# A change to a kernel

A Trainium2 kernel in raw Bass. Each change is traced through the code before it is run; then its result is given, and at the end why.

## The inputs

From the reference program:

~~~python
kernel_name = 'mk_lm_tower_d1_tok_ids768_r4_e3adf7'
~~~

The reference program's inputs, by name, type and shape:

~~~text
x: int32 [32, 128]
itok_BS_0_4999: int32 [32, 128]
mask_BS_i0_1: int32 [32, 128]
pos_BS: int32 [32, 128]
L0_tok_word_table: float32 [30522, 192]
L0_tok_domain_table: float32 [1250, 128]
L0_tok_pos_table: float32 [128, 192]
L0_tok_type_table: float32 [2, 192]
L0_tok_proj_w: float32 [192, 128]
L0_tok_proj_b: float32 [192]
L0_tok_ln_gamma: float32 [192]
L0_tok_ln_beta: float32 [192]
L0_attn_Wqr: float32 [192, 192]
L0_attn_Wqi: float32 [192, 192]
L0_attn_Wkr: float32 [192, 192]
L0_attn_Wki: float32 [192, 192]
L0_attn_Wv: float32 [192, 192]
L0_ffn_ln1_w: float32 [192]
L0_ffn_ln1_b: float32 [192]
L0_ffn_ln2_w: float32 [192]
L0_ffn_ln2_b: float32 [192]
L0_ffn_attn_qkv_w: float32 [192, 576]
L0_ffn_attn_qkv_b: float32 [576]
L0_ffn_attn_proj_w: float32 [192, 192]
L0_ffn_attn_proj_b: float32 [192]
L0_ffn_w_g: float32 [192, 8]
L0_ffn_exp_fc_w: float32 [8, 192, 768]
L0_ffn_exp_fc_b: float32 [8, 1, 768]
L0_ffn_exp_proj_w: float32 [8, 768, 192]
L0_ffn_exp_proj_b: float32 [8, 1, 192]
~~~

## The kernel

This version passes the check below. Parts that the changes do not touch are left out, as marked.

~~~python
from contextlib import ExitStack
import concourse.bass as bass
from concourse import mybir
F32 = mybir.dt.float32
F32R = mybir.dt.float32r
BF16 = mybir.dt.bfloat16
I32 = mybir.dt.int32
U32 = mybir.dt.uint32
ALU = mybir.AluOpType
ACT = mybir.ActivationFunctionType
AX = mybir.AxisListType
SEQS, SEQ, HID = 32, 128, 192
REST = HID - 128
TOKENS = SEQS * SEQ
HEADS, HEAD_DIM = 12, 16
GROUP = 4
GROUPS = SEQS // GROUP
BLOCKS = 3
JOBS = GROUP * BLOCKS
EXPERTS, TOPK, FF = 8, 2, 768
FF_CHUNKS = FF // 128
CAP = (TOPK * 5 * TOKENS) // (4 * EXPERTS)
CAP += CAP % 2
SLOTS = EXPERTS * CAP
CAP_TILES = CAP // 128
CHUNKS = [(0, 4), (4, 4), (8, 2)]
MASKED = -1.0e30
WORD_EPS, LN_EPS = 1e-12, 1e-5
PASS_SLOTS = 24
RING = 3
CAUSAL_BACK = list(range(JOBS))
MAGNITUDE_BACK = list(range(JOBS // 2)) + list(range(JOBS, JOBS + JOBS // 2))
def back_turns(slot, at):
    fills = [("probT", at.index(slot))] if slot in at else []
    return fills + [("ctx", s) for s in range(GROUP) if slot == at[3 * s + 2] + 2]
def back_fills_magnitude(slot):
    return back_turns(slot, MAGNITUDE_BACK)
def back_fills_causal(slot):
    fills = back_turns(slot, CAUSAL_BACK)
    for s in range(GROUP):
        fills += [("ctxT", s)] if slot == 3 * s + 5 else []
        fills += [("out", s)] if slot == 3 * s + 6 else []
        fills += [("zT", s)] if slot == 3 * s + 9 else []
    fills += [("logits", 0)] if slot == 19 else []
    fills += [("logitsT", 0)] if slot == 20 else []
    return fills
def projections(slot, count):
    return [("proj", k) for k in range(count) if max(0, k - 2) == slot]
def front_fills_magnitude(slot):
    return projections(slot, 9) + ([("value", slot - 19)] if 19 <= slot <= 20 else [])
def front_fills_causal(slot):
    return projections(slot, 6) + ([("value", 2 * (slot - 19) + k) for k in range(2)] if 19 <= slot <= 20 else [])
def prep_fills_embedding(slot):
    fills = [("domT", 0), ("domT", 1)] if slot == 12 else []
    fills += [("embed", 0), ("embed", 1)] if slot == 13 else []
    return fills + prep_fills(slot)
def prep_fills(slot):
    return [("xT", slot - 21)] if 21 <= slot <= 22 else []
class Phase:
    def __init__(self, sem, name, front, back, back_at, prep, values_per_fill):
        self.back_at = back_at
        self.front, self.back, self.prep, self.values_per_fill = front, back, prep, values_per_fill
        self.high_done = sem(f"{name}_high_done")
        self.scores_full = sem(f"{name}_scores_full")
        self.scores_free = sem(f"{name}_scores_free")
        self.max_done = sem(f"{name}_max_done")
        self.neg_max_done = sem(f"{name}_neg_max_done")
        self.exp_done = sem(f"{name}_exp_done")
        self.pv_done = sem(f"{name}_pv_done")
        self.ctx_copied = sem(f"{name}_ctx_copied")
# ... lines 71 to 75 left out
    def named(self, what):
        if what not in self.step:
            self.step[what] = self.sem(f"{self.name}_{what}")
        return self.step[what]
class Turn:
    def __init__(self, first, front=None, back=None, prep=None, loops=1):
        self.front, self.back, self.prep, self.first = front, back, prep, first
        self.by_slot = [[(role, f) for role, some in (("front", front), ("back", back), ("prep", prep)) if some
                         for f in {"front": some[0].front, "back": some[0].back,
                                   "prep": some[0].prep}[role](slot)]
                        for slot in range(PASS_SLOTS)]
        self.fills = sum(len(fills) for fills in self.by_slot)
        self.loops = loops
        assert loops == 1 or self.fills % RING == 0
        self.end = first + self.fills * loops
    def place(self, k, g):
        n = self.first + k
        return n % RING, n // RING + ((g - 1) * (self.fills // RING) if self.loops > 1 else 0)
    def groups(self, g):
        return [some and (some[0], g + some[1]) for some in (self.front, self.back, self.prep)]
    def schedule(self, g):
        shift = {"front": 0, "back": 1, "prep": -1}
        roles = {"front": self.front, "back": self.back, "prep": self.prep}
        by_slot = [[(roles[role][0], g + roles[role][1] + shift[role], f) for role, f in fills]
                   for fills in self.by_slot]
        flat = [f for fills in self.by_slot for _, f in fills]
        places = {f: self.place(k, g) for k, f in enumerate(flat)}
        places["input"] = self.place(-1, g)
        return by_slot, places
def tower_kernel(nc, ids, kinds, word_table, domain_table, pos_table, kind_rows, domain_w, mag_qk, mag_v,
                 causal_qk, causal_qk_b, causal_v, ln_cols, rows, out_w, gate_w, fc_w, fc_b, pj_w, pj_b, out):
    ctx = ExitStack()
    with ctx:
        def sb(name, shape, dt=F32):
            return ctx.enter_context(nc.sbuf_tensor(name, shape, dt))
        def pb(name, shape):
            return ctx.enter_context(nc.psum_tensor(name, shape, F32))
        def sem(name):
            return ctx.enter_context(nc.semaphore(name))
        token_in = nc.dram_tensor("token_in", [TOKENS, 256], F32, kind="Internal").ap()
        token_out = nc.dram_tensor("token_out", [TOPK * TOKENS, HID], F32, kind="Internal").ap()
        ps_scores = pb("ps_scores", [128, 4, 512])
        ps_ctx = pb("ps_ctx", [128, 512])
        ps_ring = pb("ps_ring", [128, RING, 512])
        resid = sb("resid", [128, SEQS, HID])
# ... lines 121 to 127 left out
        half = sb("half", [128, GROUP])
        w_hi = sb("w_hi", [128, 2, 3, 384], F32R)
        w_lo = sb("w_lo", [128, 2, 3, 384], F32R)
        v_hi = sb("v_hi", [128, 2, HID], F32R)
# ... lines 132 to 141 left out
        vals = sb("vals", [128, GROUP, HEADS, 32])
        probs = sb("probs", [128, JOBS, 4, 128])
        row_max = sb("row_max", [128, GROUP, HEADS])
        row_root = sb("row_root", [128, GROUP, HEADS])
# ... lines 146 to 195 left out
        LOW, HIGH = 128, SLOTS // 128
        PAIRS_AT_ONCE, HOT_RING = 4, 3
# ... lines 198 to 219 left out
        mag_last = Turn(mag_loop.end, front=(mag, 0), back=(mag, -1), prep=(cau, -last))
# ... lines 221 to 232 left out
        cau_w_loaded = sem("cau_w_loaded")
        cau_w_high = sem("cau_w_high")
# ... lines 235 to 246 left out
        def raw_weights(m):
            place, n = (raw, 3 * 768) if m == 3 else (work, 2 * 768)
            return (place[:, 0:n].rearrange("p (c m n) -> p c m n", c=2, m=m),
                    place[:, n:n + 2 * HID].rearrange("p (c n) -> p c n", c=2))
# ... lines 251 to 257 left out
        OUT_RING = 5
        slot_y = z_t[:, :, :].rearrange("p c t -> p (c t)")[:, 0:OUT_RING * HID].rearrange(
            "p (t d) -> p t d", t=OUT_RING)
        TAKE_TILES, TAKE_RING = 4, 4
        taken = raw.rearrange("p (r k t d) -> p r k t d", r=TAKE_RING, k=TOPK, t=TAKE_TILES)
        ps_x = [ps_ring[:, 2, :], ps_ctx[:, :]]
        TURNS = [len(range(i, CAP_TILES // 2, 2)) for i in range(2)]
        def turn_place(e, m):
            return m % 2, e * TURNS[m % 2] + m // 2
# ... lines 267 to 292 left out
        FC_RING = 3
# ... lines 294 to 302 left out
        CONST = 13 * 16
        ZERO_FILLS = TOPK * TOKENS // 1024
        WARM = {slot: 4 if slot >= 20 else 2 for slot in range(JOBS + 2, PASS_SLOTS)}
        blk = ctx.enter_context(nc.Block())
        def apart(eng):
            eng.sem_inc(wait_ended, 1)
        @blk.sync
        def _(sp):
            n = 0
            def load(dst, src, done=const_loaded):
                sp.dma_start(dst, src).then_inc(done, 16)
# ... lines 314 to 344 left out
            with sp.Fori(0, GROUPS, 1) as g:
# ... lines 346 to 349 left out
                sp.dma_start(rows_[:, :, HID:256], tiles[:, :, 128:HID]).then_inc(rows_stored, 16)
            sp.wait_ge(cau.pv_done, JOBS * GROUPS + 2)
            for e in range(EXPERTS):
                sp.dma_start(pj_bias[:, e, :], pj_b[e:e + 1, :].to_broadcast([128, HID])).then_inc(bias_loaded, 16)
# ... lines 354 to 376 left out
        def _(pool):
# ... lines 378 to 400 left out
            def power(n, src, dst, eps, p, name, base):
                k = p.named(name + "_eps")
                gp.tensor_scalar(dst, src, eps, None, ALU.add).then_inc(k, 1)
                pool.wait_ge(k, n + 1)
                gp.tensor_tensor(dst, dst, half[:, 0:dst.shape[1]], ALU.pow).then_inc(p.named(name), 1)
            def gathers(g):
                pool.wait_ge(mag.named("emb_affine0"), g + 1)
                gp.tensor_copy(id_now[:, :, :], id_all[:, :, bass.ds(GROUP * g, GROUP)]).then_inc(id_copied, 1)
                pool.wait_ge(id_copied, g + 1)
                apart(pool)
                for table, dst, done, i in ((domain_table, got_dom, dom_got, 1), (word_table, got_word, word_got, 0),
                                            (pos_table, got_pos, pos_got, 2)):
                    for s in range(GROUP):
                        gp.indirect_dma_start(dst[:, s, :], None, table[:, :],
                                              bass.IndirectOffsetOnAxis(id_now[:, i, s:s + 1], 0)
                                              ).then_inc(done, 16)
            def embedding_norms(g):
                pool.wait_ge(mag.named("emb_moments"), g + 1)
                apart(pool)
                power(g, moments[:, :, 1], rstd[:, 0, :], WORD_EPS, mag, "emb_rstd", 0)
                pool.wait_ge(mag.named("x_moments"), g + 1)
                apart(pool)
                power(g, moments[:, :, 1], rstd[:, 1, :], LN_EPS, mag, "x_rstd", 0)
            def negate_max_roots(g):
                for s in range(GROUP):
                    pool.wait_ge(mag.named("max_root_done"), GROUP * g + s + 1)
                    apart(pool)
                    gp.tensor_scalar(neg_max[:, s, :], row_root[:, s, :], -1.0, None,
                                     ALU.mult).then_inc(mag.neg_max_done, 1)
            def take_row(u, t):
                c, (t0, nt) = next((c, at) for c, at in enumerate(CHUNKS) if at[0] <= t < sum(at))
                gp.indirect_dma_start(slot_x[c][:, t - t0, :], None, token_in[:, :],
                                      bass.IndirectOffsetOnAxis(slots_now[:, u, 0, t:t + 1], 0)
                                      ).then_inc(x_loaded[c], 16)
            def put_row(e, u, t):
                pool.wait_ge(y_free[t % 2], e * (CAP_TILES // 2) + t // 2 + 2)
                apart(pool)
                gp.indirect_dma_start(token_out[:, :], bass.IndirectOffsetOnAxis(slots_now[:, u, 1, t:t + 1], 0),
                                      slot_y[:, t % OUT_RING, :], None, bounds_check=TOPK * TOKENS - 1,
                                      oob_is_err=False).then_inc(y_stored[t % OUT_RING], 16)
            def slots_at_hand(a, table, e, u, done):
                gp.tensor_copy(slots_now[:, u, a, :], table[:, bass.ds(e * CAP_TILES, CAP_TILES)]).then_inc(done, 1)
                pool.wait_ge(done, e + 1)
                apart(pool)
# ... lines 445 to 452 left out
                def expert(e, u, more):
                    if more:
                        slots_at_hand(0, slot_src, e + 1, 1 - u, src_copied)
                    slots_at_hand(1, slot_dst, e, u, dst_copied)
                    for c, (t0, nt) in enumerate(CHUNKS):
                        for t in range(t0, t0 + nt):
                            put_row(e, u, t)
                        if more:
                            pool.wait_ge(x_turned[c], e + 2)
                            apart(pool)
                            for t in range(t0, t0 + nt):
                                take_row(1 - u, t)
# ... lines 465 to 482 left out
            def z_scale(g, s):
                n = GROUP * g + s
                pool.wait_ge(cau.named("z_moments"), n + 1)
                apart(pool)
                power(n, z_moments[:, 1:2], rstd[:, 4, 0:1], LN_EPS, cau, "z_rstd", 0)
            def keep_z(g, s):
                n = GROUP * g + s
                gp.tensor_tensor(resid[:, n, :], resid[:, n, :], xin[:, n, :], ALU.add
                                 ).then_inc(cau.named("resid_added"), 1)
                pool.wait_ge(cau.named("resid_added"), n + 1)
                pool.wait_ge(z_ready, n + 1)
                apart(pool)
                gp.tensor_copy(xin[:, n, :], z[:, s % 2, :]).then_inc(z_kept, 1)
            def one_pass(turn, number):
                front, back, prep = turn.groups(number)
                if back and back[0] is cau:
                    for s in range(GROUP):
                        z_scale(back[1], s)
                        keep_z(back[1], s)
                if prep and prep[0] is mag:
                    gathers(prep[1])
                    embedding_norms(prep[1])
                elif prep:
                    layer_norm_scales(prep[1])
                if front and front[0] is mag:
                    negate_max_roots(front[1])
# ... lines 509 to 524 left out
        def _(pe):
# ... lines 526 to 531 left out
            def transpose(dst, src, n=128):
                return pe.transpose(dst, src, ident[0:n, 0:n])
            def split_product(dst, x, w_cols, v):
                pairs = ((x[0], w_cols[0]), (x[0], w_cols[1]), (x[1], w_cols[0]), (x[2], w_cols[2]),
                         (x[2], w_cols[3]))
                for k, (a, w) in enumerate(pairs):
                    lhs, rhs = (a, w) if v else (w, a)
                    last = pe.matmul(dst, lhs, rhs, start=(k == 0), stop=(k == 4))
                return last
            def taken_out(p, d, f, own):
                i, n = d[f]
                if i != own:
                    pe.wait_ge(ring_free[i], n + 2)
            def fill(p, g, f, place, d):
                i, n = place
                kind, s = f
                pe.wait_ge(ring_free[i], n + 1)
# ... lines 549 to 555 left out
                elif kind == "proj":
# ... lines 557 to 560 left out
                    last = split_product(dst, (x_hi[:, 0, :], x_lo[:, :], x_hi[:, 1, :]),
                                         (w_hi[:, 0, m, col], w_lo[:, 0, m, col], w_hi[:, 1, m, col],
                                          w_lo[:, 1, m, col]), False)
                elif kind == "value":
                    for t in range(p.values_per_fill):
                        k = 128 * (p.values_per_fill * s + t)
# ... lines 567 to 596 left out
                    taken_out(p, d, ("zT", GROUP - 1), i)
                    pe.matmul(dst[0:EXPERTS, :], g_w[:, 0, :], z_t[:, 0, :], start=True, stop=False)
                    last = pe.matmul(dst[0:EXPERTS, :], g_w[0:REST, 1, :], z_t[0:REST, 1, :],
                                     start=False, stop=True)
                elif kind == "logitsT":
                    taken_out(p, d, ("logits", s), i)
                    apart(pe)
                    for t in range(GROUP):
                        last = transpose(dst[:, 8 * t:8 * t + 8], gate_t[:, 128 * t:128 * t + 128], EXPERTS)
                elif kind == "probT":
                    pe.wait_ge(p.exp_done, JOBS * (g - 1) + s + 1)
                    for h in range(4):
                        last = transpose(dst[:, 128 * h:128 * h + 128], probs[:, s, h, :])
                elif kind == "ctx":
                    pe.wait_ge(p.ctx_copied, GROUP * (g - 1) + s + 2)
                    for b in range(BLOCKS):
                        last = transpose(dst[:, 128 * b:128 * b + 128], ctx_t[:, b, :])
                last.then_inc(ring_full[i], 1)
            def scores(p, g, j, d):
                s, b = divmod(j, 3)
                if j == 0:
                    taken_out(p, d, ("proj", 8 if p is mag else 5), None)
                for pair in range(2):
                    pe.wait_ge(p.scores_free, 2 * (JOBS * g + j) + pair + 1)
                    two = (2 * pair, 2 * pair + 1)
                    if p is mag:
                        for a, (q, k) in enumerate(((q_hi, k_hi), (q_lo, k_hi), (q_hi, k_lo))):
                            for h in two:
                                r = slice(32 * h, 32 * h + 32)
                                last = pe.matmul(ps_scores[:, h, 0:256], q[r, b, s, :],
                                                 k[r, b, s, :, :].rearrange("p m k -> p (m k)"),
                                                 start=(a == 0), stop=(a == 2))
                    else:
                        for h in two:
                            r = slice(32 * h, 32 * h + 32)
                            last = pe.matmul(ps_scores[:, h, 0:128], cau_q[r, b, s, :], cau_k[r, b, s, :],
                                             start=True, stop=True)
                    last.then_inc(p.scores_full, 1)
            def keep_clock(count):
                for _ in range(count):
                    pe.matmul(ps_ctx[:, :], w_hi[:, 0, 0, 0:128],
                              w_hi[:, 0, 0:2, :].rearrange("p m n -> p (m n)")[:, 0:512], start=True, stop=True)
            def values_product(p, gb, j, d):
                s, b = divmod(j, 3)
                i, n = d[("probT", j)]
                pe.wait_ge(ring_free[i], n + 2)
                if b == 0:
                    pe.wait_ge(p.ctx_copied, GROUP * gb + s + 1)
                for h in range(4):
                    last = pe.matmul(ps_ctx[32 * h:32 * h + 32, 128 * b:128 * b + 128],
                                     vals[:, s, 4 * b + h, :], prob_t[:, j % 2, h, :],
                                     start=True, stop=True, skip_group_check=True)
                last.then_inc(p.pv_done, 1)
            def one_pass(turn, number):
                front, back, prep = turn.groups(number)
                by_slot, places = turn.schedule(number)
                for slot in range(PASS_SLOTS):
                    if slot == 0 and back and back[0] is cau:
                        keep_clock(2)
                    for p, g, f in by_slot[slot]:
                        fill(p, g, f, places[f], places)
                    if back and slot - 1 in back[0].back_at:
                        values_product(*back, back[0].back_at.index(slot - 1), places)
                    if front and slot >= JOBS:
                        if front[0] is cau and slot >= (back[0].back_at[-1] + 3 if back else JOBS + 2):
                            keep_clock(WARM[slot])
                        scores(*front, slot - JOBS, places)
            pe.wait_ge(ident_ready, 1)
            pe.wait_ge(const_loaded, CONST)
            one_pass(lead, -1)
            pe.wait_ge(mag_w_split, 4)
            one_pass(mag_first, 0)
            with pe.Fori(1, GROUPS - 1, 1) as g:
                one_pass(mag_loop, g)
            one_pass(mag_last, GROUPS - 1)
            pe.wait_ge(cau_w_split, 2)
            one_pass(bridge, 0)
            with pe.Fori(1, GROUPS - 1, 1) as g:
                one_pass(cau_loop, g)
            one_pass(cau_last, GROUPS - 1)
            one_pass(tail, GROUPS)
            pe.wait_ge(hot_ready, 1)
            hots = hot[:, :, :].rearrange("p t e -> p (t e)")
            pe.matmul(ps_scores[:, 0, :], below[:, :], hots, start=True, stop=True)
            pe.matmul(ps_scores[:, 1, :], ones_b[:, :], hots, start=True, stop=True).then_inc(ranked, 1)
            chunks = TOPK * SEQS // PAIRS_AT_ONCE
            for q in range(chunks):
                pe.wait_ge(hots_made, q + 1)
                k, at = divmod(q, chunks // TOPK)
                for j in range(PAIRS_AT_ONCE):
                    last = pe.matmul(ps_scores[:, 2 + k, 0:HIGH], low_hot[:, q % HOT_RING, j, :],
                                     high_hot[:, q % HOT_RING, j, :], start=(at == 0 and j == 0),
                                     stop=(at == chunks // TOPK - 1 and j == PAIRS_AT_ONCE - 1))
                last.then_inc(hots_used, 1)
            for i in range(2):
# ... lines 692 to 698 left out
            def turn_x(e, c):
                t0, nt = CHUNKS[c]
                pe.wait_ge(x_loaded[c], e * (16 * nt) + 16 * nt)
                for m in range(t0 // 2, (t0 + nt) // 2):
# ... lines 703 to 709 left out
                    last.then_inc(ex_turn_full[i], 1)
                pe.transpose(ps_scores[0:32, 3, 0:128], slot_x[c][:, nt - 1, 0:32], ident[:, :]
                             ).then_inc(x_turned[c], 1)
            def first_layer(u, e, c):
# ... lines 714 to 720 left out
                for f_ in range(FF_CHUNKS):
                    i = f_ % FC_RING
                    pe.wait_ge(gelu_done[i], e * 6 + 2 * c + f_ // FC_RING + 1)
                    col = slice(128 * f_, 128 * f_ + 128)
                    split_product(ps_scores[:, i, tok], (x_hi[:, 0, tok], x_lo[:, tok], x_hi[:, 1, tok]),
                                  (fc_hi[:, u, 0, col], fc_lo[:, u, 0, col], fc_hi[:, u, 1, col],
                                   fc_lo[:, u, 1, col]), False
# ... lines 728 to 742 left out
            def expert(r, u, more):
# ... lines 744 to 753 left out
                second_layer(r, u, e, 2)
                pe.transpose(ps_scores[0:32, 3, 0:128], ident[:, 0:32], ident[:, :]).then_inc(pj_used[u], 1)
            turn_x(0, 0)
            with pe.Fori(0, EXPERTS // 2 - 1, 1) as r:
# ... lines 758 to 762 left out
        def _(act):
            sc = nc.scalar
            def split_weights_high(loaded, done, m):
                act.wait_ge(loaded, 6 * 16)
                raw_qk, raw_v = raw_weights(m)
                sc.activation(w_hi[:, :, 0:m, :], raw_qk, ACT.Copy).then_inc(done, 1)
                sc.activation(v_hi[:, :, :], raw_v, ACT.Copy).then_inc(done, 1)
            def fill(p, f, place, d):
                i, n = place
                kind, s = f
                src = ps_ring[:, i, :]
                if kind in ("embed", "out", "logitsT", "probT", "ctx"):
                    return
                act.wait_ge(ring_full[i], n + 1)
                tok = slice(128 * s, 128 * s + 128)
                if kind == "xT":
                    two = slice(256 * s, 256 * s + 256)
                    by_chunk = src.rearrange("p (s c t) -> p c s t", s=2, c=2)
                    if p is mag:
                        sc.activation(x_hi[:, :, two].rearrange("p c (s t) -> p c s t", s=2), by_chunk,
                                      ACT.Copy).then_inc(p.high_done, 1)
                    else:
                        if s > 0:
                            fi, fn = d[("xT", s - 1)]
                            act.wait_ge(ring_free[fi], fn + 2)
                        for c in range(2):
                            last = sc.activation(x_full[:, c, :].rearrange("p (s t) -> p s t", s=2),
                                                 by_chunk[:, c, :, :], ACT.Identity, bias=ln_c[:, 2 + c:3 + c],
                                                 scale=ln_c[:, c:c + 1])
                        last.then_inc(p.high_done, 1)
                elif kind == "proj":
                    m, b = divmod(s, 3)
                    dst = q_hi[:, b, :, :] if m == 0 else k_hi[:, b, :, m - 1, :]
                    view = src.rearrange("p (s k) -> p s k", s=GROUP)
                    if p is mag:
                        sc.activation(dst, view, ACT.Copy).then_inc(p.high_done, 1)
                    else:
                        sc.activation((cau_q, cau_k)[m][:, b, :, :], view, ACT.Identity,
                                      bias=qk_b[:, s:s + 1]).then_inc(ring_free[i], 1)
                elif kind == "value":
                    if p is mag:
                        sc.activation(vals[:, 2 * s:2 * s + 2, :, 0:HEAD_DIM],
                                      src[:, 0:2 * HID].rearrange("p (s h d) -> p s h d", s=2, h=HEADS),
                                      ACT.Copy).then_inc(ring_free[i], 1)
                elif kind == "domT":
                    sc.activation(dom_t[:, 2 * s:2 * s + 2, :], src[:, 0:256].rearrange("p (s t) -> p s t", s=2),
                                  ACT.Copy).then_inc(ring_free[i], 1)
                elif kind == "ctxT":
                    sc.activation(ctxn_t, src[:, 0:256].rearrange("p (c t) -> p c t", c=2),
                                  ACT.Copy).then_inc(ring_free[i], 1)
                elif kind == "zT":
                    sc.activation(z_t[:, 0, tok], src[:, 0:128], ACT.Identity, bias=ln_c[:, 6:7],
                                  scale=ln_c[:, 4:5]).then_inc(z_used, 1)
                    sc.activation(z_t[0:REST, 1, tok], src[0:REST, 128:256], ACT.Identity,
                                  bias=ln_c[0:REST, 7:8], scale=ln_c[0:REST, 5:6]).then_inc(ring_free[i], 1)
                elif kind == "logits":
                    sc.activation(gate_t, src[0:EXPERTS, :],
                                  ACT.Copy).then_inc(ring_free[i], 1)
            def exps(p, gb, j):
                s, b = divmod(j, 3)
                if b == 0:
                    if p is cau:
                        act.wait_ge(cau.scores_free, 2 * (JOBS * gb + 3 * s + 3) + 2)
                    else:
                        act.wait_ge(mag.neg_max_done, GROUP * gb + s + 1)
                        act.wait_ge(mag.named("root_done"), JOBS * gb + 3 * s + 3)
                for h in range(4):
                    last = sc.activation(probs[:, j, h, :], probs[:, j, h, :], ACT.Exp,
                                         bias=neg_max[:, s, 4 * b + h:4 * b + h + 1],
                                         scale=1.0 if p is mag else -1.0)
                last.then_inc(p.exp_done, 1)
            early = {"mag": 0, "cau": 6}
            def squares(g, j):
                act.wait_ge(mag.max_done, JOBS * g + j + 1)
                for pair in range(2):
                    act.wait_ge(mag.scores_full, 2 * (JOBS * g + j) + pair + 1)
                    h = slice(2 * pair, 2 * pair + 2)
                    sc.activation(square[:, j % 2, h, :, :].rearrange("p h m k -> p h (m k)"),
                                  ps_scores[:, h, 0:256], ACT.Square).then_inc(mag.scores_free, 1)
            def roots(g, j):
                s, b = divmod(j, 3)
                act.wait_ge(mag.max_done, JOBS * g + j + 1 + 2)
                if b == 2:
                    sc.activation(row_root[:, s, :], row_max[:, s, :], ACT.Sqrt, scale=1.0 / HEAD_DIM
                                  ).then_inc(mag.named("max_root_done"), 1)
                sc.activation(probs[:, j, :, :], probs[:, j, :, :], ACT.Sqrt, scale=1.0 / HEAD_DIM
                              ).then_inc(mag.named("root_done"), 1)
            def copy_ctx(p, gb, s):
                act.wait_ge(p.pv_done, JOBS * gb + 3 * s + 3 + 2)
                sc.activation(ctx_t[:, :, :], ps_ctx[:, 0:384].rearrange("p (b q) -> p b q", b=3),
                              ACT.Copy).then_inc(p.ctx_copied, 1)
            def one_pass(turn, number):
                front, back, prep = turn.groups(number)
                by_slot, places = turn.schedule(number)
                for slot in range(PASS_SLOTS):
                    fills = list(by_slot[slot])
                    for turn_of in range(2):
                        if slot == 0 and back and front:
                            p, _, f = fills.pop(0)
                            fill(p, f, places[f], places)
                        if back and slot + turn_of in back[0].back_at and (turn_of or slot == 0):
                            j = back[0].back_at.index(slot + turn_of)
                            if j >= early[back[0].name]:
                                exps(*back, j)
                    for p, _, f in fills:
                        fill(p, f, places[f], places)
                    for s in range(GROUP):
                        if back and slot == back[0].back_at[3 * s + 2] + 1:
                            copy_ctx(*back, s)
                    if front and front[0] is cau and 17 <= slot < 17 + early["cau"]:
                        exps(*front, slot - 17)
                    if front and front[0] is mag and slot >= JOBS:
                        j = slot - JOBS
                        squares(front[1], j)
                        for k in range(JOBS - 2):
                            if slot == max(JOBS + 2 + k, 17 + k // 2):
                                roots(front[1], k)
                    if turn is mag_last and slot == 21:
                        split_weights_high(cau_w_loaded, cau_w_high, 2)
                if front and front[0] is mag:
                    roots(front[1], JOBS - 2)
                    roots(front[1], JOBS - 1)
            act.wait_ge(const_loaded, CONST)
            split_weights_high(mag_w_loaded, mag_w_high, 3)
            one_pass(lead, -1)
            one_pass(mag_first, 0)
            with act.Fori(1, GROUPS - 1, 1) as g:
                one_pass(mag_loop, g)
            one_pass(mag_last, GROUPS - 1)
            one_pass(bridge, 0)
            with act.Fori(1, GROUPS - 1, 1) as g:
                one_pass(cau_loop, g)
            one_pass(cau_last, GROUPS - 1)
            one_pass(tail, GROUPS)
            act.wait_ge(gap_ready, 1)
            sc.activation(gap[:, 1, :], gap[:, 0, :], ACT.Exp).then_inc(gap_exp, 1)
# ... lines 899 to 905 left out
            def expert_weights_high(e, u):
                act.wait_ge(raw_loaded, 48 * e + 48)
                apart(act)
                sc.activation(fc_hi[:, u, :, :], raw_fc, ACT.Copy).then_inc(fc_high, 1)
# ... lines 910 to 925 left out
            def gelus(e, c):
                nt = CHUNKS[c][1]
                for f_ in range(FF_CHUNKS):
                    i = f_ % FC_RING
                    act.wait_ge(fc_full[i], e * 6 + 2 * c + f_ // FC_RING + 1)
                    apart(act)
                    sc.activation(hidden[:, c % 2, f_, 0:128 * nt], ps_scores[:, i, 0:128 * nt], ACT.Gelu,
                                  bias=fc_bias[:, e, f_:f_ + 1]).then_inc(gelu_done[i], 1)
            def expert(e, u, more):
                gelus(e, 0)
                whole_x(e, 1)
                if more:
                    expert_weights_high(e + 1, 1 - u)
                gelus(e, 1)
                whole_x(e, 2)
                gelus(e, 2)
                if more:
                    whole_x(e + 1, 0)
# ... lines 944 to 956 left out
        def _(dve):
            ve = nc.vector
            f = lambda a: a.bitcast(F32)
            def split_weights_low(loaded, high, done, m):
                dve.wait_ge(loaded, 6 * 16)
                dve.wait_ge(high, 2)
                raw_qk, raw_v = raw_weights(m)
                ve.tensor_tensor(w_lo[:, :, 0:m, :], raw_qk, f(w_hi[:, :, 0:m, :]),
                                 ALU.subtract).then_inc(done, 1)
                ve.tensor_tensor(v_lo[:, :, :], raw_v, f(v_hi[:, :, :]), ALU.subtract).then_inc(done, 1)
            def negate_imaginary_keys():
                for w in (w_hi, w_lo):
                    v = w[:, :, 2, :].rearrange("p c (h x) -> p c h x", x=32)[:, :, :, 0:HEAD_DIM]
                    ve.tensor_scalar(v, f(v), -1.0, None, ALU.mult).then_inc(mag_w_split, 1)
            def fill(p, g, fl, place):
                i, n = place
                kind, s = fl
# ... lines 974 to 1012 left out
                elif kind == "probT":
                    dve.wait_ge(ring_full[i], n + 1)
                    dve.wait_ge(p.pv_done, JOBS * (g - 1) + s + 1)
                    ve.tensor_copy(prob_t[:, s % 2, :, :], src.rearrange("p (h q) -> p h q", h=4)
                                   ).then_inc(free, 1)
# ... lines 1018 to 1050 left out
            def high_count(p, g, fl):
                kind, s = fl
                per = 2 + (9 if p is mag else 0)
                return per * g + (s if kind == "xT" else 2 + s) + 1
            def normalise_z(p, gb, s):
                t = GROUP * gb + s
                dve.wait_ge(p.named("z_rstd"), t + 1)
                dve.wait_ge(p.named("z_moments"), t + 1)
                dve.wait_ge(z_used, t + 1)
                dve.wait_ge(z_kept, t + 1)
                ve.tensor_scalar(z[:, s % 2, :], xin[:, t, :], z_moments[:, 0:1], rstd[:, 4, 0:1],
                                 ALU.subtract, ALU.mult).then_inc(z_ready, 1)
            def maxima(p, g, j):
                s, b = divmod(j, 3)
                for pair in range(2):
                    if p is mag:
                        dve.wait_ge(mag.scores_free, 2 * (JOBS * g + j) + pair + 1 + 2)
                    else:
                        dve.wait_ge(cau.scores_full, 2 * (JOBS * g + j) + pair + 1)
                    apart(dve)
                    for h in (2 * pair, 2 * pair + 1):
                        if p is mag:
                            a, c = square[:, j % 2, h, 0, :], square[:, j % 2, h, 1, :]
                        else:
                            a, c = ps_scores[:, h, 0:128], causal[:, :]
                        if p is mag:
                            last = ve.tensor_tensor_reduce(out=probs[:, j, h, :], in0=a, in1=c, scale=1.0,
                                                           scalar=-3.0e38, op0=ALU.add, op1=ALU.max,
                                                           accum_out=row_max[:, s, 4 * b + h:4 * b + h + 1])
                        else:
                            last = ve.tensor_tensor_reduce(out=probs[:, j, h, :], in0=a, in1=c,
                                                           scale=-(HEAD_DIM ** -0.5), scalar=3.0e38,
                                                           op0=ALU.add, op1=ALU.min,
                                                           accum_out=neg_max[:, s, 4 * b + h:4 * b + h + 1])
                    if p is cau:
                        last.then_inc(cau.scores_free, 1)
                if p is mag:
                    last.then_inc(p.max_done, 1)
            def lay_kinds(g):
                ve.tensor_scalar(kind_hot[0:2, :], kind_i[:, bass.ds(512 * g, 512)], kind_sc[:, 0:1],
                                 kind_sc[:, 1:2], ALU.mult, ALU.add).then_inc(mag.named("kinds_done"), 1)
            def add_positions(g):
                dve.wait_ge(word_got, 16 * GROUP * (g + 1))
                dve.wait_ge(pos_got, 16 * GROUP * (g + 1))
                ve.tensor_tensor(got_word[:, :, :], got_word[:, :, :], got_pos[:, :, :], ALU.add
                                 ).then_inc(mag.named("pos_added"), 1)
                dve.wait_ge(mag.named("pos_added"), g + 1)
            def group_moments(p, src, g, name):
                for s in range(GROUP):
                    last = ve.bn_stats(stats[:, s, :], src(s))
                last.then_inc(p.named(name + "_stats"), 1)
                dve.wait_ge(p.named(name + "_stats"), g + 1)
                apart(dve)
                for s in range(GROUP):
                    last = ve.bn_aggr(moments[:, s, :], stats[:, s, :])
                last.then_inc(p.named(name), 1)
            def scale_tile(dst, src, s, r):
                return ve.tensor_scalar(dst, src, moments[:, s, 0:1], rstd[:, r, s:s + 1], ALU.subtract, ALU.mult)
            def dup_view(a):
                return a.unsqueeze(1).to_broadcast([128, 2, REST])
            def embedding_step(g, slot, places):
                tiles = resid[:, bass.ds(GROUP * g, GROUP), :]
                if slot == 11:
                    lay_kinds(g)
                elif slot == 12:
                    add_positions(g)
                elif slot == 14:
                    i, n = places[("embed", 1)]
                    dve.wait_ge(ring_free[i], n + 2)
                    apart(dve)
                    group_moments(mag, lambda s: got_word[:, s, :], g, "emb_moments")
                elif slot == 15:
                    dve.wait_ge(mag.named("emb_moments"), g + 1)
                    dve.wait_ge(mag.named("emb_rstd"), g + 1)
                    for s in range(GROUP):
                        last = scale_tile(got_word[:, s, :], got_word[:, s, :], s, 0)
                    last.then_inc(mag.named("emb_scaled"), 1)
                elif slot in (16, 17):
                    i_row, op, src = ((0, ALU.mult, got_word[:, :, :]), (1, ALU.add, tiles))[slot - 16]
                    dve.wait_ge(mag.named("emb_affine0" if i_row else "emb_scaled"), g + 1 + i_row)
                    ve.tensor_tensor(tiles, src, row_c[:, i_row, :].unsqueeze(1).to_broadcast([128, GROUP, HID]),
                                     op).then_inc(mag.named(f"emb_affine{i_row}"), 1)
                elif slot == 18:
                    dve.wait_ge(mag.named("emb_affine1"), g + 1)
                    apart(dve)
                    group_moments(mag, lambda s: resid[:, GROUP * g + s, :], g, "x_moments")
                elif slot in (19, 20):
                    if slot == 19:
                        dve.wait_ge(mag.named("x_moments"), g + 1)
                        dve.wait_ge(mag.named("x_rstd"), g + 1)
                    for s in (2 * (slot - 19), 2 * (slot - 19) + 1):
                        t = GROUP * g + s
                        scale_tile(xn[:, s, 0:128], resid[:, t, 0:128], s, 1)
                        scale_tile(xn[:, s, 128:256].rearrange("p (c d) -> p c d", c=2),
                                   dup_view(resid[:, t, 128:HID]), s, 1).then_inc(mag.x_ready, 1)
            def causal_input_step(g, slot):
                stats_done, in_done = cau.named("moments_stats"), cau.named("x_in")
                if slot in (14, 15):
                    if isinstance(g, int) and slot == 14:
                        dve.wait_ge(mag.ctx_done, GROUP * (g + 1))
                    for s in (2 * (slot - 14), 2 * (slot - 14) + 1):
# ... lines 1152 to 1166 left out
                elif slot in (19, 20):
# ... lines 1168 to 1170 left out
                    for s in (2 * (slot - 19), 2 * (slot - 19) + 1):
# ... lines 1172 to 1174 left out
                        ve.tensor_scalar(xn[:, s, 128:256].rearrange("p (c d) -> p c d", c=2),
                                         dup_view(xin[:, t, 128:HID]), r, None, ALU.mult).then_inc(cau.x_ready, 1)
            count = [0]
            def step(ins):
                count[0] += 1
                ins.then_inc(route, 1)
                dve.wait_ge(route, count[0])
            def order_experts(first, end):
                for t in range(first, end):
                    last = ve.max(best[:, t, :], logits[:, t, :])
                step(last)
                for t in range(first, end):
                    last = ve.max_index(best_at[:, t, :], best[:, t, :], logits[:, t, :])
                step(last)
            def one_pass(turn, number):
                front, back, prep = turn.groups(number)
                by_slot, places = turn.schedule(number)
                for slot in range(PASS_SLOTS):
                    if turn is tail and slot == 19:
                        i, n = cau_last.schedule(number - 1)[1][("logitsT", 0)]
                        dve.wait_ge(ring_free[i], n + 2)
                        order_experts(0, SEQS - GROUP)
                    for p, g, fl in by_slot[slot]:
                        fill(p, g, fl, places[fl])
                    if back and back[0] is cau and slot >= 7 and (slot - 7) % 3 == 0 and (slot - 7) // 3 < GROUP:
                        normalise_z(*back, (slot - 7) // 3)
                    if front and slot >= JOBS:
                        maxima(*front, slot - JOBS)
                    if turn is mag_last and slot == 21:
                        split_weights_low(cau_w_loaded, cau_w_high, cau_w_split, 2)
                    if prep and prep[0] is mag:
                        embedding_step(prep[1], slot, places)
                    elif prep:
                        causal_input_step(prep[1], slot)
            def route_tokens():
                for i in range(RING):
                    dve.wait_ge(ring_free[i], (tail.end - i - 1) // RING + 1 + 1)
                order_experts(SEQS - GROUP, SEQS)
                ve.tensor_tensor(gap[:, 0, :], best[:, :, 1], best[:, :, 0], ALU.subtract).then_inc(gap_ready, 1)
                step(ve.tensor_copy(choice[:, :, :], best_at[:, :, 0:TOPK].rearrange("p t k -> p k t")))
                chosen = choice[:, :, :].rearrange("p k t -> p (k t)")
                pairs = TOPK * SEQS
                dve.wait_ge(number_made, 1)
                ve.tensor_tensor(hot[:, :, :], number[:, 0:EXPERTS].unsqueeze(1).to_broadcast([128, pairs, EXPERTS]),
                                 chosen.unsqueeze(2).to_broadcast([128, pairs, EXPERTS]),
                                 ALU.is_equal).then_inc(hot_ready, 1)
                dve.wait_ge(ranked, 1)
                dve.wait_ge(hot_ready, 1)
                total = ps_scores[:, 1, :].rearrange("p (t e) -> p t e", e=EXPERTS)
                for e in range(EXPERTS):
                    last = ve.tensor_tensor_scan(rank_e[:, :, e], one_f[:, :], total[:, :, e], 0.0,
# ... lines 1226 to 1228 left out
                step(ve.tensor_tensor(rank_e[:, :, :], rank_e[:, :, :],
                                      ps_scores[:, 0, :].rearrange("p (t e) -> p t e", e=EXPERTS), ALU.add))
                step(ve.tensor_tensor(rank_e[:, :, :], rank_e[:, :, :], hot[:, :, :], ALU.mult))
                ranks = rank[:, :, :].rearrange("p k t -> p (k t)")
# ... lines 1233 to 1257 left out
                second, token, empty = (of_slot[:, i, :] for i in range(3))
                step(ve.tensor_copy(second, ps_scores[:, 3, 0:HIGH]))
                step(ve.tensor_tensor(token, second, ps_scores[:, 2, 0:HIGH], ALU.add))
                ve.tensor_scalar(slot_src[:, :], token, -1.0, 0.0, ALU.add, ALU.max).then_inc(map_ready, 1)
                step(ve.tensor_scalar(second, second, 0.0, float(TOKENS), ALU.is_gt, ALU.mult))
                step(ve.tensor_scalar(empty, token, 0.0, float(4 * TOKENS), ALU.is_equal, ALU.mult))
# ... lines 1264 to 1273 left out
                def split_weights(e, u):
                    dve.wait_ge(raw_loaded, 48 * e + 48)
                    dve.wait_ge(fc_high, e + 1)
                    ve.tensor_tensor(fc_lo[:, u, :, :], raw_fc, f(fc_hi[:, u, :, :]), ALU.subtract
                                     ).then_inc(raw_split, 1)
                def split_x(e, c):
                    t0, nt = CHUNKS[c]
                    hl = slice(REST, 128)
                    for m in range(t0 // 2, (t0 + nt) // 2):
                        tok = slice(128 * (2 * m - t0), 128 * (2 * m - t0) + 256)
                        dve.wait_ge(ex_whole, e * (CAP_TILES // 2) + m + 1)
                        ve.tensor_copy(x_hi[:, :, tok], x_full[:, :, :]).then_inc(ex_high, 1)
                        dve.wait_ge(ex_high, e * (CAP_TILES // 2) + m + 1)
                        ve.tensor_tensor(x_lo[:, tok], x_full[:, 0, :], f(x_hi[:, 0, tok]), ALU.subtract)
                        ve.tensor_tensor(x_hi[hl, 1, tok], x_full[hl, 1, :], f(x_hi[hl, 1, tok]),
                                         ALU.subtract).then_inc(ex_turn_free[m % 2], 1)
                def add_bias(e, c):
                    t0, nt = CHUNKS[c]
                    for t in range(t0, t0 + nt):
                        i, n = t % 2, e * (CAP_TILES // 2) + t // 2
                        dve.wait_ge(y_full[i], n + 1)
                        o = t % OUT_RING
                        if not (isinstance(e, int) and e == 0 and t < OUT_RING):
                            dve.wait_ge(y_stored[o], e * (16 * CAP_TILES // OUT_RING) + 16 * (t // OUT_RING))
                        ve.tensor_tensor(slot_y[:, o, :], ps_ring[:, i, 0:HID], pj_bias[:, e, :], ALU.add
                                         ).then_inc(y_free[i], 1)
                def expert(e, u, more):
                    split_x(e, 1)
                    if more:
                        split_weights(e + 1, 1 - u)
                    add_bias(e, 0)
                    split_x(e, 2)
                    add_bias(e, 1)
                    if more:
                        split_x(e + 1, 0)
                    add_bias(e, 2)
# ... lines 1310 to 1358 left out
def kernel(**inputs):
# ... lines 1360 to 1364 left out
    def by_head(a):
        return a.reshape(HID, HEADS, HEAD_DIM)
    wqr, wqi, wkr, wki, wv = (g(attn + n).T for n in ("Wqr", "Wqi", "Wkr", "Wki", "Wv"))
    pair = lambda a, b: np.concatenate([by_head(a), by_head(b)], axis=2).reshape(HID, 384)
# ... lines 1369 to 1400 left out
    args = [nc.dram_tensor(name, list(a.shape), mybir.dt.from_np(a.dtype), kind="ExternalInput").ap()
            for name, a in arrays.items()]
    out = nc.dram_tensor("out", [SEQS, SEQ, HID], F32, kind="ExternalOutput").ap()
# ... lines 1404 to 1407 left out
~~~

## The check

Each version is built for the chip and then run in the instruction-level simulator with its race detector on. The run must end, and the outputs must be finite and agree with the reference within bounds. A version can fail by a data race, a semaphore race, a deadlock, NaN or inf, wrong values, a read of memory that it has not written, or a refusal by the build. The simulator fills memory that was never written with NaN and refuses most reads of bytes that still belong to an earlier tile.

## Change 1, to the kernel above

~~~diff
--- before.py
+++ after.py
@@ -29,7 +29,7 @@
 PASS_SLOTS = 24
 RING = 3
 CAUSAL_BACK = list(range(JOBS))
-MAGNITUDE_BACK = list(range(JOBS // 2)) + list(range(JOBS, JOBS + JOBS // 2))
+MAGNITUDE_BACK = list(range(4)) + list(range(JOBS, 2 * JOBS - 4))
 def back_turns(slot, at):
     fills = [("probT", at.index(slot))] if slot in at else []
     return fills + [("ctx", s) for s in range(GROUP) if slot == at[3 * s + 2] + 2]
@@ -47,9 +47,9 @@
 def projections(slot, count):
     return [("proj", k) for k in range(count) if max(0, k - 2) == slot]
 def front_fills_magnitude(slot):
-    return projections(slot, 9) + ([("value", slot - 19)] if 19 <= slot <= 20 else [])
+    return projections(slot, 9) + ([("value", 0), ("value", 1)] if slot == 21 else [])
 def front_fills_causal(slot):
-    return projections(slot, 6) + ([("value", 2 * (slot - 19) + k) for k in range(2)] if 19 <= slot <= 20 else [])
+    return projections(slot, 6) + ([("value", 2 * (slot - 21) + k) for k in range(2)] if 21 <= slot <= 22 else [])
 def prep_fills_embedding(slot):
     fills = [("domT", 0), ("domT", 1)] if slot == 12 else []
     fills += [("embed", 0), ("embed", 1)] if slot == 13 else []
@@ -612,7 +612,7 @@
                     for b in range(BLOCKS):
                         last = transpose(dst[:, 128 * b:128 * b + 128], ctx_t[:, b, :])
                 last.then_inc(ring_full[i], 1)
-            def scores(p, g, j, d):
+            def scores(p, g, j, d, slot):
                 s, b = divmod(j, 3)
                 if j == 0:
                     taken_out(p, d, ("proj", 8 if p is mag else 5), None)
@@ -620,6 +620,7 @@
                     pe.wait_ge(p.scores_free, 2 * (JOBS * g + j) + pair + 1)
                     two = (2 * pair, 2 * pair + 1)
                     if p is mag:
+                        keep_clock(1 if slot >= 20 else 1, ps_scores[:, 2 * pair, :])
                         for a, (q, k) in enumerate(((q_hi, k_hi), (q_lo, k_hi), (q_hi, k_lo))):
                             for h in two:
                                 r = slice(32 * h, 32 * h + 32)
@@ -632,9 +633,9 @@
                             last = pe.matmul(ps_scores[:, h, 0:128], cau_q[r, b, s, :], cau_k[r, b, s, :],
                                              start=True, stop=True)
                     last.then_inc(p.scores_full, 1)
-            def keep_clock(count):
+            def keep_clock(count, place=ps_ctx[:, :]):
                 for _ in range(count):
-                    pe.matmul(ps_ctx[:, :], w_hi[:, 0, 0, 0:128],
+                    pe.matmul(place, w_hi[:, 0, 0, 0:128],
                               w_hi[:, 0, 0:2, :].rearrange("p m n -> p (m n)")[:, 0:512], start=True, stop=True)
             def values_product(p, gb, j, d):
                 s, b = divmod(j, 3)
@@ -660,7 +661,7 @@
                     if front and slot >= JOBS:
                         if front[0] is cau and slot >= (back[0].back_at[-1] + 3 if back else JOBS + 2):
                             keep_clock(WARM[slot])
-                        scores(*front, slot - JOBS, places)
+                        scores(*front, slot - JOBS, places, slot)
             pe.wait_ge(ident_ready, 1)
             pe.wait_ge(const_loaded, CONST)
             one_pass(lead, -1)
@@ -860,10 +861,9 @@
                         if slot == 0 and back and front:
                             p, _, f = fills.pop(0)
                             fill(p, f, places[f], places)
-                        if back and slot + turn_of in back[0].back_at and (turn_of or slot == 0):
-                            j = back[0].back_at.index(slot + turn_of)
-                            if j >= early[back[0].name]:
-                                exps(*back, j)
+                        j = slot + turn_of
+                        if back and j < JOBS and j >= early[back[0].name] and (turn_of or slot == 0):
+                            exps(*back, j)
                     for p, _, f in fills:
                         fill(p, f, places[f], places)
                     for s in range(GROUP):
@@ -874,10 +874,9 @@
                     if front and front[0] is mag and slot >= JOBS:
                         j = slot - JOBS
                         squares(front[1], j)
-                        for k in range(JOBS - 2):
-                            if slot == max(JOBS + 2 + k, 17 + k // 2):
-                                roots(front[1], k)
-                    if turn is mag_last and slot == 21:
+                        if j >= 2:
+                            roots(front[1], j - 2)
+                    if turn is mag_last and slot == 22:
                         split_weights_high(cau_w_loaded, cau_w_high, 2)
                 if front and front[0] is mag:
                     roots(front[1], JOBS - 2)
@@ -1200,7 +1199,7 @@
                         normalise_z(*back, (slot - 7) // 3)
                     if front and slot >= JOBS:
                         maxima(*front, slot - JOBS)
-                    if turn is mag_last and slot == 21:
+                    if turn is mag_last and slot == 22:
                         split_weights_low(cau_w_loaded, cau_w_high, cau_w_split, 2)
                     if prep and prep[0] is mag:
                         embedding_step(prep[1], slot, places)
~~~

### Trace

1. Hunks in order.
 - `MAGNITUDE_BACK` becomes 0..3 then 12..19. This moves the probT fills, the ctx fills, `values_product` and `copy_ctx` for a magnitude back (`ps_ring`, `ps_ctx`, `prob_t`, `ctx_t`).
 - Both mag value fills move to slot 21. Causal values 0,1 move to slot 21 and 2,3 to slot 22 (`v_hi`, `v_lo`, `x_hi`, `vals`).
 - `scores` gains `slot` and, for mag, one `keep_clock` per pair into `ps_scores[:, 2 * pair, :]`, which reads `w_hi`.
 - `keep_clock` takes a `place`, and the caller passes `slot`.
 - ACT issues `exps` for j = slot + turn_of below 12, instead of by `back_at`.
 - `roots(j - 2)` is issued at slot 12 + j. The causal weight split on ACT and DVE moves from slot 21 to slot 22 of `mag_last`.

2. Fill counts. A mag loop pass has 9 proj + 2 value + 12 probT + 4 ctx + 2 domT + 2 embed + 2 xT = 33, a multiple of `RING`. Nothing was added or dropped, and all engines derive places from one schedule. The assertion still holds.

3. Magnitude back. probT j=0..3 is at slots 0..3 and j=4..11 at 12..19. `values_product` follows one slot later, 13..20 for j=4..11. `copy_ctx` falls at 3, 14, 17, 20 and the ctx fills at 4, 15, 18, 21. Is `ctx_t` overwritten too early? Copy s=2 waits for `pv_done` of j=8, issued by PE at slot 17, after the ctx fill of s=1 at slot 15; the page on TensorE in the Trainium skill says matmuls complete in program order. Copy s=3 waits for j=11 at slot 20, after ctx s=2 at slot 18. Closed.

4. Does an exp come too late, or too often? ACT slot 0 gives j=0 and 1, slot 1 gives 2, and slot 10 gives 11: twelve in all. For cau, j >= 6 arises at slots 5..10, as before, with 0..5 issued in the previous pass. The waits `mag.neg_max_done` and `root_done` concern the previous pass, whose `roots` 10 and 11 close it; Pool's negation waits on those only. No cycle appears.

5. `probs` reuse. PE reads job j in probT at slot 12 + (j - 4) for j >= 4, and DVE's `maxima` overwrites it at slot 12 + j. DVE's probT fill waits `ring_full` first, four slots earlier. Jobs 0..3 were read at slots 0..3. Closed in mag passes and in `bridge` alike.

6. `roots(j - 2)` waits `max_done` at JOBS*g + (j-2) + 3 = JOBS*g + j + 1, the same value that `squares(j)` has just waited for. j runs 2..11, giving roots 0..9; 10 and 11 follow after the pass. No new stall.

7. `vals`. Mag value fills on ACT at slot 21 write `vals` of all four sequences. The last reader is `values_product(11)` at PE slot 20, and ACT's `copy_ctx` at slot 20 waited `pv_done` for it. In `bridge` the `ring_full` of value 0 comes from a PE matmul later than that product. Ordered.

8. x tiles. PE slot 21 in a mag pass runs value0, value1, ctx3, xT0. ACT waits `ring_full` for both values before evacuating xT0 to `x_hi`. For cau, values 0,1 precede xT0 (tokens 0..255), and values 2,3 precede xT1 (tokens 256..511). DVE's writing lines for these kinds are left out; nothing printed conflicts.

9. `keep_clock` destination. The name is defined before `scores` is called, and `ps_scores[:, 2 * pair, :]` is 128 x 512 fp32, one bank. It runs after `pe.wait_ge(p.scores_free, ...)`, so ACT has finished reading that pair. The real product then begins with `start=(a == 0)`, so the filler is overwritten in columns 0:256; columns 256:512 are read by nobody in the printed mag code. Full-array and 32-row matmuls now meet in one bank, but the full one occupies every row group. In `bridge`, `keep_clock(WARM[slot])` starts at 19 + 3 = 22, after PE has waited for the fourth ctx copy. The destinations are sound.

10. `keep_clock` source. It reads `w_hi[:, 0, 0, 0:128]` and `w_hi[:, 0, 0:2, :]`. Who writes these? Initially ACT does, closed by `pe.wait_ge(mag_w_split, 4)` before `mag_first`. Then comes `split_weights_high(cau_w_loaded, cau_w_high, 2)`, whose line `sc.activation(w_hi[:, :, 0:m, :], raw_qk, ACT.Copy)` with m=2 covers exactly the bytes read.
 Before the change, magnitude reads of `w_hi` ended with the proj fills at slot 6. Now every mag `scores` call reads it, through j=11 at slot 23 of `mag_last`.

11. Is the slot 23 read ordered before the ACT write at slot 22? With g=7, ACT at slot 22 does `squares(7, 10)`, waiting `scores_full` at 2*(84+10)+1 = 189 and then 190. Those increments are on the products of j=10, so they cover the fillers of j=10. Then `roots(7, 8)` waits `max_done` at 84+8+3 = 95, which is DVE's job 8. Then `act.wait_ge(loaded, 6 * 16)`, and the copy into `w_hi` starts.
 PE at slot 23, job 11, waits `scores_free` at 2*95+1 = 191 for pair 0 and 192 for pair 1. With the two initial credits implied by the `+ 2` in `maxima`, these are the squares of job 10. So PE may run both fillers any time after those squares, just when ACT goes on to `roots(8)` and the split. `scores_full` 191 and 192, which would prove the fillers finished, are first waited for by ACT in `squares(7, 11)` at slot 23, after the split.

12. Could the opposite order hold, with the read after the write? `pe.wait_ge(cau_w_split, 2)` stands after `one_pass(mag_last, ...)`, so no. Could `cau_w_loaded` carry the order? SP's waits are in lines left out; an edge from the job 11 products into that load would be needed, and no printed line shows one. The other ACT waits of slot 22, such as the `ring_full` of xT1, come from PE or DVE instructions issued before job 11.

13. The remaining split places. `v_hi` and `v_lo` are read by value fills at slot 21, whose `ring_full` ACT has waited for; DVE's split waits `high`. These are ordered. `w_lo` is not read by the filler. Only `w_hi` is exposed.

14. Weighing. Ring, `probs`, `vals`, `ctx_t` and the semaphore counts close, and no waiting cycle was found. The filler results are discarded, so output values should remain right. What remains is PE reading `w_hi` for job 11 of `mag_last` while ACT rewrites it with causal weights, with neither order enforced. The forecast is a data race on `w_hi`, reported in the last magnitude pass.

Verdict before the run: it fails with a data race (chance of passing: 6 in 100).

### Result

The version failed with a data race.

~~~text
RaceCondition: Single-core race (core 0)
READ(w_hi) without proper synchronization with prior op WRITE(w_hi) which is Activation instruction #805, but this READ is only synchronized with Activation instructions through #801.
Prior Instruction I-5777 : ACT Activation wait:S[cau_w_loaded]>=96 out=[dt.float32r@w_hi_set:[[2304, 128], [1152, 2], [1, 768]]] in=[dt.float32@work_set:[[4096, 128], [1, 1536]], 0, 1, 0] func=ActivationFunctionType.Copy  update:S[cau_w_high]++1
Current Instruction I-2507 :  PE Matmult wait:S[mag_scores_free]>=191 out=[dt.float32@ps_scores_set:[[2048, 128], [1, 512]]] in=[dt.float32r@w_hi_set:[[2304, 128], [1, 512]], dt.float32r@w_hi_set:[[2304, 128], [1, 128]]] start_tensor_calc=True stop_tensor_calc=True tile_size=(128, 128) tile_position=(0, 0) 
~~~

## Trying a fix

Step 11 found this fault: PE's read of `w_hi` waiting `mag_scores_free` >= 191 is job 11's first filler, and ACT's write waiting `cau_w_loaded` >= 96 is the slot 22 split. The split must follow `squares(7, 11)`, whose `scores_full` waits prove those fillers finished.

~~~diff
--- before.py
+++ after.py
@@ -877,5 +877,5 @@
                         if j >= 2:
                             roots(front[1], j - 2)
-                    if turn is mag_last and slot == 22:
+                    if turn is mag_last and slot == 23:
                         split_weights_high(cau_w_loaded, cau_w_high, 2)
                 if front and front[0] is mag:
@@ -1200,5 +1200,5 @@
                     if front and slot >= JOBS:
                         maxima(*front, slot - JOBS)
-                    if turn is mag_last and slot == 22:
+                    if turn is mag_last and slot == 23:
                         split_weights_low(cau_w_loaded, cau_w_high, cau_w_split, 2)
                     if prep and prep[0] is mag:
~~~

ACT now waits `scores_full` 191 and 192 before it writes `w_hi`, and both increments follow job 11's fillers. DVE splits after `maxima(7, 11)`, so `roots` 10 and 11 still get their counts, and PE waits `cau_w_split` only after job 11: no cycle. Semaphore totals are unchanged. The remaining risk is a second race in left-out lines, over `work` or the moved value fills; it looks small. Chance of passing: 84 in 100.

The patched version passed the check.

The run confirms that the patched version is free of this race and that no second fault shows; it was not run on a chip. The patch cures the fault and keeps all fillers, but gives up one slot of the split's lead. DVE's hunk was not tested alone.

"The split must follow": dropping job 11's fillers would also serve. "both increments follow job 11's fillers": 191 follows pair 0's filler, and 192 follows both.

## Why change 1 failed

The deciding rule comes from the message: a read must be synchronized with the conflicting write. The waits come from the code. In the passing kernel the last magnitude reads of `w_hi` were the proj fills at slot 6, whose `ring_full` ACT had awaited.

On a chip the overlap is real, but by the code this race would not change outputs: filler results are overwritten in columns 0:256 by `start=(a == 0)`, and no printed magnitude line reads columns 256:512. Not run.

The trace in hindsight. The forecast was right. Steps 10 and 11 decided it; 191 and 192, 189 and 190, and 95 for `roots(7, 8)` all recount correctly.

Step 10, "covers exactly the bytes read": false. The copy writes 2 x 768 columns per partition, while the filler reads 512 of them; the overlap stands.

Step 4, "Pool's negation waits on those only": false. It waits on `max_root_done`, which roots 2, 5, 8 and 11 raise and root 10 does not; when `prep` is mag, Pool also runs `gathers` and `embedding_norms`, with their waits, before it. The verdict does not rest on this.

Step 9's "the full one occupies every row group" is true, but that no PSUM collision can follow from it is an inference. The Trainium skill's PSUM page reports collisions between TensorE writes from different row tiles of one tiling mode into one bank and quadrant. The patched version still issues these fillers and passed only in the simulator; this run does not test full-array beside 32-row matmuls in one bank on a chip.

Steps 8 and 12 rested partly on left-out lines. The message settles the doubt in step 12: `cau_w_loaded` carries no order from job 11.

To carry over. When filler matmuls borrow a weight buffer as their source, check their last read against the next rewrite of that buffer, and make sure that the rewrite is ordered after that read, by the writer's own wait or through a chain of waits over other engines, even if the filler's result is discarded.
